# A change to a kernel

A Trainium2 kernel in raw Bass for eight cores. Each change is traced through the code before it is run; then its result is given, and at the end why.

## The inputs

From the reference program:

~~~python
kernel_name = 'mk_conv_seq_d2_conv_nchw192_9d1003'
~~~

The reference program's inputs, by name, type and shape, before any split over the cores:

~~~text
x: float32 [4, 192, 128, 128]
L0_conv_g1: float32 [192]
L0_conv_b1: float32 [192]
L0_conv_w_qkv: float32 [576, 192, 1, 1]
L0_conv_w_dw: float32 [576, 1, 3, 3]
L0_conv_temp: float32 [6, 1, 1]
L0_conv_w_head: float32 [6, 6, 3, 3]
L0_conv_w_proj: float32 [192, 192, 1, 1]
L0_conv_g2: float32 [192]
L0_conv_b2: float32 [192]
L0_conv_w_fc1: float32 [384, 192]
L0_conv_b_fc1: float32 [384]
L0_conv_w_fc2: float32 [192, 384]
L0_conv_b_fc2: float32 [192]
L0_conv_w_sa: float32 [1, 192, 3, 3]
L0_conv_b_sa: float32 [1]
L1_conv_ln_w: float32 [192]
L1_conv_ln_b: float32 [192]
L1_conv_in_proj_w: float32 [384, 192]
L1_conv_conv_w: float32 [192, 1, 3, 3]
L1_conv_conv_b: float32 [192]
L1_conv_x_proj_w: float32 [4, 20, 192]
L1_conv_dt_proj_w: float32 [4, 192, 12]
L1_conv_dt_proj_b: float32 [4, 192]
L1_conv_A_log: float32 [4, 192, 4]
L1_conv_Ds: float32 [4, 192]
L1_conv_out_norm_w: float32 [192]
L1_conv_out_norm_b: float32 [192]
L1_conv_out_proj_w: float32 [192, 192]
~~~

## The kernel

This version passes the check below. Parts that the changes do not touch are left out, as marked.

~~~python
import concourse.bass as bass
from concourse import mybir
from contextlib import ExitStack
import numpy as np
FP32 = mybir.dt.float32
BF16 = mybir.dt.bfloat16
FP32R = mybir.dt.float32r
ALU = mybir.AluOpType
ACT = mybir.ActivationFunctionType
AXX = mybir.AxisListType.X
B, C, HH, WW = 1, 192, 128, 128
CORES, IMAGES = 8, 4
L = HH * WW
P = 96
ROWS = 4
NPX = ROWS * WW
CHUNKS = HH // ROWS
HEADS, HD = 6, 32
HID = 384
TAPS = [(dy, dx) for dy in range(3) for dx in range(3)]
PLANE = (HH + 2) * (WW + 2)
LN_EPS = 1e-5
DMA = 16
# ... lines 24 to 29 left out
        self.pairs = b * (CHUNKS // 2) + self.half
# ... lines 31 to 33 left out
        self.is_first = known and self.s == 0
        self.is_real = not known or 0 <= self.s < CHUNKS
        self.is_last = known and self.s == CHUNKS
        self.is_convolved = self.is_real or self.is_last
    def back(self, k):
        return Chunk(self.b, self.j, self.i - k)
# ... lines 40 to 52 left out
def attention_statistics(nc, d):
    with ExitStack() as ctx:
        def sb(name, shape, dt=FP32):
            return ctx.enter_context(nc.sbuf_tensor("a_" + name, shape, dt))
        def ps(name, shape):
            return ctx.enter_context(nc.psum_tensor("a_" + name, shape, FP32))
# ... lines 59 to 61 left out
        def sem(name):
            sems.append(nc.alloc_semaphore("a_" + name))
            return sems[-1]
        PRODS = 6
        mean_w = sb("mean_w", [P, P])
        ones = sb("ones", [P, P])
        ident = sb("ident", [P, P])
# ... lines 69 to 75 stand in the diff
        head_mask = sb("head_mask", [P, 2, 3, C])
        head_conv = sb("head_conv", [P, 2, 3, C])
        consts = sb("consts", [P, 2])
        x_sum = sb("x_sum", [P, NPX])
        sq_sum = sb("sq_sum", [P, NPX])
# ... lines 81 to 95 stand in the diff
        qkt = sb("qkt", [128, ROWS, 2, 2, P])
        gs = sb("gs", [P, 2, HD])
# ... lines 98 to 100 left out
        nk = sb("nk", [P, 2, HD])
        nqs = sb("nqs", [P, 2])
        nks = sb("nks", [P, 2, HD])
        s_pad = sb("s_pad", [P, 2, HD + 2])
        mx = sb("mx", [P, 2])
        ex = sb("ex", [P, 2, HD])
        sm = sb("sm", [P, 2])
# ... lines 108 to 119 stand in the diff
        end_loaded = sem("end_loaded")
        v_prep = sem("v_prep")
# ... lines 122 to 124 left out
        v_stored = [sem(f"v_stored{p}") for p in range(2)]
        border_zero = sem("border_zero")
        square_seq = sem("square_seq")
        k_squared = sem("k_squared")
# ... lines 129 to 133 left out
        xc_ready = sem("xc_ready")
        sq_ready = sem("sq_ready")
# ... lines 136 to 142 stand in the diff
        zero_row_ready = sem("zero_row_ready")
        zeros_ready = sem("zeros_ready")
        carried = sem("carried")
        raw_ready = sem("raw_ready")
# ... lines 147 to 163 stand in the diff
        x1v = d["x1"].rearrange("b (h p) n -> b p h n", h=2)
        vv = d["v"].rearrange("b (h p) n -> b p h n", h=2)
# ... lines 166 to 168 left out
        def _(sp):
# ... lines 170 to 173 left out
            def store_x1(k):
                sp.wait_ge(x1_ready, k.q + 1)
                sp.dma_start(x1v[k.b, :, :, bass.ds(k.s * NPX, NPX)], x1[k.p][:]).then_inc(x1_stored[k.p], DMA)
            def store_v(k):
                sp.wait_ge(qkv_evac, k.q * 6 + 6)
                px = bass.ds((k.s * ROWS + 1) * WW, NPX)
                sp.dma_start(vv[k.b, :, :, px], v_raw[k.p][:]).then_inc(v_stored[k.p], DMA)
# ... lines 181 to 204 left out
            for dst, src in loads:
                sp.dma_start(dst[:], src).then_inc(w_loaded, DMA)
            for dst, src in end_loads:
                sp.dma_start(dst[:], src).then_inc(end_loaded, DMA)
            sp.wait_ge(zero_row_ready, 1)
            for row in (0, HH + 1):
                for h in range(2):
                    sp.dma_start(vv[0, :, h, row * WW:(row + 1) * WW], zeros[:]).then_inc(border_zero, DMA)
# ... lines 213 to 216 left out
            for p in range(2):
                sp.wait_ge(v_stored[p], DMA * B * CHUNKS // 2)
            sp.wait_ge(mt_stored, DMA * B)
        @block.gpsimd
        def _(pool):
# ... lines 222 to 231 left out
            last.then_inc(w_ready, 1)
            def clear(rows):
                z = zeros[:, None, None, :].to_broadcast(rows.shape)
                nc.gpsimd.tensor_tensor(rows, z, z, ALU.add).then_inc(zeros_ready, 1)
            def sum_x(k):
                pool.wait_ge(x_loaded[k.p], (k.pairs + 1) * DMA)
                pool.wait_ge(mu_ready, k.q)
                nc.gpsimd.tensor_tensor(x_sum[:], x_in[k.p][:, 0], x_in[k.p][:, 1], ALU.add).then_inc(x_summed, 1)
            def sum_squares(k):
                pool.wait_ge(sq_ready, k.q + 1)
                pool.wait_ge(var_ready, k.q)
                nc.gpsimd.tensor_tensor(sq_sum[:], sq[:, 0], sq[:, 1], ALU.add).then_inc(sq_summed, 1)
            def start(b):
                pool.wait_ge(zero_row_ready, 1)
                pool.wait_ge(img_done, b)
                clear(raw[0][:, :, 0:2, 1:WW + 1])
            def add(k, t):
# ... lines 249 to 265 stand in the diff
                if k.back(1).is_real:
                    sum_squares(k.back(1))
                if k.back(3).is_convolved:
                    for t in range(1, 9):
                        add(k.back(3), t)
# ... lines 271 to 312 stand in the diff
                mu = stat_ps[:].unsqueeze(1).broadcast_to([P, 2, NPX])
                nc.vector.tensor_tensor(xc[k.p][:], x_in[k.p][:], mu, ALU.subtract).then_inc(xc_ready, 1)
# ... lines 315 to 342 stand in the diff
                    nc.vector.tensor_tensor(head_w[:, :, 3 * dx:3 * dx + 3, :], head_w[:, :, 3 * dx:3 * dx + 3, :],
                                            head_mask[:], ALU.mult).then_inc(v_prep, 1)
                dve.wait_ge(v_prep, 3)
                hw = head_w[:].rearrange("p h (x y) c -> p h x y c", x=3)
                for h in range(2):
                    nc.vector.tensor_tensor(head_conv[:, h], hw[:, h, :, 0, :], hw[:, h, :, 1, :], ALU.add).then_inc(v_prep, 1)
                dve.wait_ge(v_prep, 5)
                for h in range(2):
                    last = nc.vector.tensor_tensor(head_conv[:, h], head_conv[:, h], hw[:, h, :, 2, :], ALU.add)
                last.then_inc(head_ready, 1)
            def end(b):
                prepare_head()
                n = [0]
                def link(ins):
                    n[0] += 1
                    ins.then_inc(fin_v, 1)
# ... lines 359 to 361 left out
                dve.wait_ge(gram_done, (b + 1) * (CHUNKS + 1))
                dve.wait_ge(k_squared, (b + 1) * (CHUNKS + 1))
# ... lines 364 to 400 left out
                for h in range(2):
                    for j in range(3):
                        r = slice(32 * j, 32 * j + 32)
                        last = nc.vector.tensor_scalar(attn_bd[r, h, r], ex[r, h], sm[r, h:h + 1], None, ALU.mult)
# ... lines 405 to 407 left out
                dve.wait_ge(mt_stored, b * DMA)
                nc.vector.tensor_copy(mt[:], mt_ps).then_inc(img_done, 1)
# ... lines 410 to 458 stand in the diff
                chunk, tap = divmod(k.c * PTAPS + t - PRODS, PTAPS)
# ... lines 460 to 472 stand in the diff
                        act.wait_ge(square_seq, k.c * 2 + h)
                    ins = nc.scalar.activation(k_squares[:, rows], kc[k.p][:, h, rows], ACT.Square,
                                               accum_out=k_sums[:, h, k.c:k.c + 1])
                    ins.then_inc(square_seq, 1)
# ... lines 477 to 518 stand in the diff
                nc.scalar.activation(nqs[:], nq[:], ACT.Sqrt, bias=consts[:, 1:2])
                nc.scalar.activation(nks[:], nk[:], ACT.Sqrt, bias=consts[:, 1:2]).then_inc(fin_s, 1)
                nc.scalar.preload_act_table_set("natural_log_exp_and_others")
                act.wait_ge(fin_v, b * FIN_V + 14)
                for h in range(2):
                    last = nc.scalar.activation(ex[:, h], conv_ps[:, h], ACT.Exp, bias=mx[:, h:h + 1],
                                                accum_out=sm[:, h:h + 1])
                last.then_inc(fin_s, 1)
            nc.scalar.preload_act_table_set("natural_log_exp_and_others")
# ... lines 528 to 580 stand in the diff
                nc.tensor.matmul(stat_ps[:], mean_w[:], sq_sum[:], start=True, stop=True).then_inc(var_ready, 1)
# ... lines 582 to 603 stand in the diff
                    last = nc.tensor.matmul(nk_ps[:, h], ones[:], dk[:, h], start=True, stop=True)
                last.then_inc(fin_t, 1)
# ... lines 606 to 608 left out
                for o in range(2):
                    for n, (h, dx) in enumerate((h, dx) for h in range(2) for dx in range(3)):
                        last = nc.tensor.matmul(conv_ps[:, o], head_conv[:, h, dx, o * P:(o + 1) * P],
                                                s_pad[:, h, dx:dx + HD], start=(n == 0), stop=(n == 5))
# ... lines 613 to 618 left out
def attention_and_mlp(nc, d):
    with ExitStack() as ctx:
        def sb(name, shape, dt=FP32):
            return ctx.enter_context(nc.sbuf_tensor("b_" + name, shape, dt))
        def ps(name, shape):
            return ctx.enter_context(nc.psum_tensor("b_" + name, shape, FP32))
# ... lines 625 to 627 left out
        def sem(name):
            sems.append(nc.alloc_semaphore("b_" + name))
            return sems[-1]
# ... lines 631 to 636 stand in the diff
        w2_high, w2_low = sb("w2_high", [128, 3, C], FP32R), sb("w2_low", [128, 3, C], FP32R)
        w2 = sb("w2", [128, 3, C])
        b2 = sb("b2", [P, 2])
        wsa = sb("wsa", [P, 2, 9])
        consts = sb("consts", [P, 2])
        zeros = sb("zeros", [9 * PLANE // 1300, 1300])
        mt = sb("mt", [P, 2, C])
        x1 = [sb(f"x1{p}", [P, 2, NPX]) for p in range(2)]
        wdw = sb("wdw", [P, 6, 9])
        raw = [sb(f"raw{p}", [P, 2, ROWS + 2, WW + 2]) for p in range(2)]
        prod = [sb(f"prod{i}", [P, ROWS, WW]) for i in range(PRODS)]
        v = [sb(f"v{p}", [P, 2, ROWS, WW]) for p in range(2)]
        x2 = [sb(f"x2{p}", [P, 2, NPX]) for p in range(2)]
# ... lines 650 to 654 left out
        rstd = sb("rstd", [P, 2, NPX])
# ... lines 656 to 661 left out
        o_ps = ps("o_ps", [P, 2, NPX])
        stat_ps = ps("stat_ps", [P, NPX])
# ... lines 664 to 666 left out
        w_loaded = sem("w_loaded")
        w_ready = sem("w_ready")
# ... lines 669 to 674 left out
        conv_seq = sem("conv_seq")
        prod_ready = sem("prod_ready")
        add_seq = sem("add_seq")
# ... lines 678 to 680 left out
        x2_ready = sem("x2_ready")
# ... lines 682 to 685 left out
        ln_done = sem("ln_done")
        r_ready = sem("r_ready")
        xr_done = sem("xr_done")
# ... lines 689 to 697 left out
        y_ready = sem("y_ready")
# ... lines 699 to 705 stand in the diff
        class Turn:
            def __init__(self, j, i, b=0):
                self.j, self.i, self.p, self.b = j, i, i % 2, b
                self.q = 2 * j + i
                self.pairs = j + i // 2
                known = isinstance(j, int)
                self.is_first = known and self.q == 0
                self.is_real = not known or 0 <= self.q < TOTAL
            def back(self, k):
                return Turn(self.j, self.i - k, self.b)
# ... lines 716 to 730 left out
        def _(sp):
            def load(b, s, p, waits=True):
                if waits:
                    sp.wait_ge(x2_ready, b * CHUNKS + s - 1)
                px = bass.ds(s * NPX, NPX)
                sp.dma_start(x1[p][:], x1v[b, :, :, px]).then_inc(xv_loaded[p], DMA)
# ... lines 737 to 740 left out
            def store_x2(b, s, p):
                sp.wait_ge(x2_ready, b * CHUNKS + s + 1)
                sp.dma_start(x2v[b, :, :, bass.ds(s * NPX, NPX)], x2[p][:]).then_inc(x2_stored[p], DMA)
# ... lines 744 to 795 left out
        def _(pool):
# ... lines 797 to 811 left out
            def add(k, t):
                pool.wait_ge(prod_ready, k.q * PTAPS + t + 1)
                if t == 1:
                    if k.q >= 2:
                        pool.wait_ge(o_ready, k.q - 1)
                    first = prod[(k.q * PTAPS) % PRODS][:]
                else:
                    pool.wait_ge(add_seq, k.q * PSUMS + t - 1)
                    first = v[k.p][:, 1]
                nc.gpsimd.tensor_tensor(v[k.p][:, 1], first, prod[(k.q * PTAPS + t) % PRODS][:], ALU.add).then_inc(add_seq, 1)
# ... lines 822 to 836 left out
        def _(dve):
            dve.wait_ge(w_loaded, DMA * len(loads))
            dve.wait_ge(w_ready, 1)
            nc.vector.tensor_copy(w1_high[:], w1[:])
            nc.vector.tensor_copy(w2_high[:], w2[:]).then_inc(w_high, 1)
            dve.wait_ge(w_high, 1)
            nc.vector.tensor_tensor(w1_low[:], w1[:], w1_high[:].bitcast(FP32), ALU.subtract)
            nc.vector.tensor_tensor(w2_low[:], w2[:], w2_high[:].bitcast(FP32), ALU.subtract).then_inc(w_split, 1)
            def center(k):
                dve.wait_ge(mu_ready, k.q + 1)
                dve.wait_ge(x2_ready, k.q + 1)
                dve.wait_ge(xg_ready, k.q)
                mu = stat_ps[:].unsqueeze(1).broadcast_to([P, 2, NPX])
                nc.vector.tensor_tensor(xn[k.p][:], x2[k.p][:], mu, ALU.subtract).then_inc(xc_ready, 1)
            def add_x1(k):
                dve.wait_ge(xv_loaded[k.p], (k.pairs + 1) * IN_DMAS * DMA)
                dve.wait_ge(o_ready, k.q + 1)
# ... lines 854 to 860 stand in the diff
                r = rstd[:, 1:2, :].broadcast_to([P, 2, NPX])
                nc.vector.tensor_tensor(xn[k.p][:], xn[k.p][:], r, ALU.mult).then_inc(xr_done, 1)
                dve.wait_ge(xr_done, k.q + 1)
                for h in range(2):
                    last = nc.vector.tensor_scalar(xg[k.p][:, h], xn[k.p][:, h], ln_gb[:, h, 0:1], ln_gb[:, h, 1:2],
                                                   ALU.mult, ALU.add)
# ... lines 867 to 885 left out
            def conv(k, lo, hi):
                if not k.is_real:
                    return
                for t in range(lo, hi):
                    dy, dx = TAPS[t]
                    window = raw[k.p][:, 0, dy:dy + ROWS, dx:dx + WW]
                    w = wdw[:, 4, t:t + 1]
                    if t == 0:
                        dve.wait_ge(xv_loaded[k.p], (k.pairs + 1) * IN_DMAS * DMA)
                        if k.q >= 2:
                            dve.wait_ge(o_ready, k.q - 1)
                        ins = nc.vector.tensor_scalar(v[k.p][:, 0], window, w, None, ALU.mult)
                    else:
                        dve.wait_ge(conv_seq, k.q * VTAPS + t)
                        ins = nc.vector.scalar_tensor_tensor(v[k.p][:, 0], window, w, v[k.p][:, 0], ALU.mult, ALU.add)
                    ins.then_inc(conv_seq, 1)
# ... lines 902 to 929 left out
        def _(act):
# ... lines 931 to 953 left out
            def products(k, lo, hi):
                if not k.is_real:
                    return
                for t in range(lo, hi):
                    if t == 0:
                        act.wait_ge(xv_loaded[k.p], (k.pairs + 1) * IN_DMAS * DMA)
                    chunk, tap = divmod(k.q * PTAPS + t - PRODS, PTAPS)
                    if chunk >= 0:
                        act.wait_ge(add_seq, chunk * PSUMS + max(tap, 1))
                    dy, dx = TAPS[t]
                    nc.scalar.activation(prod[(k.q * PTAPS + t) % PRODS][:], raw[k.p][:, 1, dy:dy + ROWS, dx:dx + WW],
                                         ACT.Identity, scale=wdw[:, 5, t:t + 1], bias=consts[:, 1:2]).then_inc(prod_ready, 1)
# ... lines 966 to 1054 left out
def gate_and_scan_inputs(nc, d):
    with ExitStack() as ctx:
        def sb(name, shape, dt=FP32):
            return ctx.enter_context(nc.sbuf_tensor("c_" + name, shape, dt))
        def ps(name, shape):
            return ctx.enter_context(nc.psum_tensor("c_" + name, shape, FP32))
# ... lines 1061 to 1063 left out
        def sem(name):
            sems.append(nc.alloc_semaphore("c_" + name))
            return sems[-1]
        mean_w = sb("mean_w", [P, P])
        ones = sb("ones", [P, P])
        ln_gb = sb("ln_gb", [P, 2, 2])
# ... lines 1070 to 1074 left out
        consts = sb("consts", [P, 2])
        b_half = sb("b_half", [P, 1])
        bias_in = sb("bias_in", [P, 4])
        x2 = [sb(f"x2{p}", [P, 2, NPX]) for p in range(2)]
# ... lines 1079 to 1087 left out
        prod = [sb(f"prod{p}", [P, 2, ROWS, WW]) for p in range(2)]
        rstd = sb("rstd", [P, 2, NPX])
        raw = [sb(f"raw{p}", [P, 2, ROWS + 2, WW + 2]) for p in range(2)]
# ... lines 1091 to 1101 left out
        w_loaded = sem("w_loaded")
        w_ready = sem("w_ready")
# ... lines 1104 to 1107 left out
        bias_ready = sem("bias_ready")
# ... lines 1109 to 1111 left out
        prod_ready = sem("prod_ready")
# ... lines 1113 to 1122 left out
        ln_done = sem("ln_done")
        r_ready = sem("r_ready")
# ... lines 1125 to 1130 left out
        carried = sem("carried")
        raw_ready = sem("raw_ready")
        conv_seq = sem("conv_seq")
# ... lines 1134 to 1138 left out
        VTAPS = 16
        loads = [(ln_gb, d["ln3_gb"]), (w_in, d["w_in"]), (cw, d["cw"]), (cb, d["cb"]), (w_x, d["w_x"]), (b_sa, d["b_sa"])]
# ... lines 1141 to 1144 left out
        def _(sp):
# ... lines 1146 to 1166 left out
            def store_u(k):
                lo, hi = 1 if k.is_first else 0, 1 if k.is_last else ROWS
# ... lines 1169 to 1270 left out
        def _(dve):
# ... lines 1272 to 1279 left out
            def conv(k, lo, hi):
                if lo == 0:
                    dve.wait_ge(raw_ready, k.c + 1)
                    dve.wait_ge(u_ready, k.c - 1) if not k.is_first else dve.wait_ge(u_ready, k.c)
                for i in range(lo, hi):
                    (dy, dx), h, t = TAPS[i // 2], i % 2, i // 2
                    window = raw[k.p][:, h, dy:dy + ROWS, dx:dx + WW]
                    w = cw[:, h, t:t + 1]
                    if t == 0:
                        ins = nc.vector.tensor_scalar(acc[k.p][:, h], window, w, None, ALU.mult)
                    else:
                        dve.wait_ge(conv_seq, k.c * VTAPS + i - 1)
                        ins = nc.vector.scalar_tensor_tensor(acc[k.p][:, h], window, w, acc[k.p][:, h], ALU.mult, ALU.add)
                    ins.then_inc(conv_seq, 1)
# ... lines 1294 to 1311 left out
            def step(k):
                now, older = k.back(1), k.back(3)
# ... lines 1314 to 1325 left out
        def _(act):
# ... lines 1327 to 1344 left out
            def rows_above(k):
                if k.is_first:
                    act.wait_ge(zeros_ready, k.b * 2 + 1)
                    return
                act.wait_ge(conv_seq, k.back(1).c * VTAPS)
                act.wait_ge(prod_ready, k.back(1).c)
                act.wait_ge(raw_ready, k.c)
                nc.scalar.copy(raw[k.p][:, :, 0:2, 1:WW + 1],
                               raw[1 - k.p][:, :, ROWS:ROWS + 2, 1:WW + 1]).then_inc(carried, 1)
                if k.is_last:
                    act.wait_ge(zeros_ready, k.b * 2 + 2)
                    act.wait_ge(carried, (k.b + 1) * CHUNKS)
                    act.sem_inc(raw_ready, 1)
# ... lines 1358 to 1423 left out
            def project(k, outs):
                pe.wait_ge(xg_ready, k.q + 1)
                for t in outs:
                    if t == 0:
                        pe.wait_ge(x_evac, k.q * 2)
                    if t == 2:
                        pe.wait_ge(z_ready, k.q)
                    for h in range(2):
                        last = nc.tensor.matmul(xz_ps[t][:], w_in[:, h, P * t:P * t + P], xg[k.p][:, h],
                                                start=(h == 0), stop=(h == 1))
                    last.then_inc(xz_ready, 1)
# ... lines 1435 to 1474 left out
        def sb(name, shape, dt=FP32):
            return ctx.enter_context(nc.sbuf_tensor("t_" + name, shape, dt))
# ... lines 1477 to 1479 left out
        def sem(name):
            sems.append(nc.alloc_semaphore("t_" + name))
            return sems[-1]
# ... lines 1483 to 1502 left out
        turned = sem("turned")
# ... lines 1504 to 1545 left out
            def turn(n):
                columns = rows[BY_COL:2 * BY_COL, :].rearrange("p (h w) -> p w h", w=STRIP)
                nc.vector.tensor_copy(cut(flat[BY_COL:2 * BY_COL, :], n).rearrange("p (w h) -> p w h", h=HH),
                                      columns[:, n * STEP_COLS:(n + 1) * STEP_COLS, :]).then_inc(by_col, 1)
# ... lines 1550 to 1575 left out
LANES = 128
# ... lines 1577 to 1588 left out
        self.first = k == order[0]
# ... lines 1590 to 1622 left out
    tiles = [[(True, False, 0, False, forward), (True, True, 1, False, forward)],
             [(False, False, 2, True, backward), (False, True, 1, False, forward),
              (False, True, 3, True, backward), (False, False, 0, False, range(OUT_UNITS))]]
# ... lines 1626 to 1630 left out
        x.gives, x.begun, x.added, x.products = gives, begun, added, products
        x.row, x.slot = row, row % ROW_DEPTH
# ... lines 1633 to 1644 left out
        def sb(name, shape, dt=FP32):
            return ctx.enter_context(nc.sbuf_tensor("d_" + name, shape, dt))
        def ps(name, shape):
            return ctx.enter_context(nc.psum_tensor("d_" + name, shape, FP32))
# ... lines 1649 to 1651 left out
        def sem(name):
            sems.append(nc.alloc_semaphore("d_" + name))
            return sems[-1]
# ... lines 1655 to 1663 left out
        ident = sb("ident", [LANES, LANES])
# ... lines 1665 to 1691 left out
        w_loaded = sem("w_loaded")
# ... lines 1693 to 1700 left out
        raw_ready = sem("raw_ready")
# ... lines 1702 to 2123 left out
        def sb(name, shape, dt=FP32):
            return ctx.enter_context(nc.sbuf_tensor("e_" + name, shape, dt))
        def ps(name, shape):
            return ctx.enter_context(nc.psum_tensor("e_" + name, shape, FP32))
# ... lines 2128 to 2130 left out
        def sem(name):
            sems.append(nc.alloc_semaphore("e_" + name))
            return sems[-1]
        mean_w = sb("mean_w", [P, P])
        ln_gb = sb("ln_gb", [P, 2, 2])
        w_out = sb("w_out", [P, 2, C])
        consts = sb("consts", [P, 2])
# ... lines 2138 to 2147 left out
        rstd = sb("rstd", [P, 2, NPX])
        stat_ps = [ps(f"stat_ps{i}", [P, NPX]) for i in range(2)]
        o_ps = [ps(f"o_ps{p}", [P, 2, NPX]) for p in range(2)]
        w_loaded = sem("w_loaded")
        w_ready = sem("w_ready")
# ... lines 2153 to 2160 left out
        ln_done = sem("ln_done")
        r_ready = sem("r_ready")
# ... lines 2163 to 2168 left out
        loads = [(ln_gb, d["ln4_gb"]), (w_out, d["w_out"])]
# ... lines 2170 to 2178 left out
            def back(self, k):
                return Chunk(self.j, self.i - k)
# ... lines 2181 to 2204 left out
            def turn(b, j, i, more):
                store(b, j * DEEP + i, i)
                for load, ahead in ((load_zx, DEEP), (load_y, 2 * DEEP - 1)):
                    s, p = j * DEEP + i + ahead, (i + ahead) % DEEP
                    if not isinstance(j, int) or s < CHUNKS:
                        load(b, s, p)
                    elif more:
                        load(b + 1, s - CHUNKS, p)
# ... lines 2213 to 2310 left out
            def project(k, o):
                if o == 0:
                    pe.wait_ge(yz_ready, k.q + 1)
                    if not k.is_first:
                        pe.wait_ge(out_ready, k.q - 1)
                for h in range(2):
                    last = nc.tensor.matmul(o_ps[k.i % 2][:, o], w_out[:, h, P * o:P * o + P], yz[k.p][:, h],
                                            start=(h == 0), stop=(h == 1))
                if o == 1:
                    last.then_inc(o_ready, 1)
# ... lines 2321 to 2338 left out
def layout(inputs):
    a = {k: np.asarray(v) for k, v in inputs.items()}
    C, P = 192, 96
# ... lines 2342 to 2453 left out
~~~

## The check

Each version is built for the chip and then run in the instruction-level simulator with its race detector on. The run must end, and the outputs must be finite and agree with the reference within bounds. A version can fail by a data race, a semaphore race, a deadlock, NaN or inf, wrong values, a read of memory that it has not written, or a refusal by the build. The simulator fills memory that was never written with NaN and refuses most reads of bytes that still belong to an earlier tile.

## Change 1, to the kernel above

~~~diff
--- before.py
+++ after.py
@@ -69,7 +69,7 @@
         ln_gb = sb("ln_gb", [P, 2, 2])
         wqkv = sb("wqkv", [P, 2, 3 * C])
         wdw = sb("wdw", [P, 6, 9])
-        qdiag = sb("qdiag", [P, 9, P])
+        qkv_bias = sb("qkv_bias", [P, 6])
         wproj = sb("wproj", [P, 2, C])
         temp = sb("temp", [P, 2])
         head_w = sb("head_w", [P, 2, 9, C])
@@ -81,15 +81,14 @@
         x_in = [sb(f"x_in{p}", [P, 2, NPX]) for p in range(2)]
         xc = [sb(f"xc{p}", [P, 2, NPX]) for p in range(2)]
         sq = sb("sq", [P, 2, NPX])
-        rstd = sb("rstd", [P, 2, NPX])
+        log_var = sb("log_var", [P, NPX])
         x1 = [sb(f"x1{p}", [P, 2, NPX]) for p in range(2)]
         raw = [sb(f"raw{p}", [P, 4, ROWS + 2, WW + 2]) for p in range(2)]
         v_raw = [sb(f"v_raw{p}", [P, 2, NPX]) for p in range(2)]
         zeros = sb("zeros", [P, WW])
-        prod = [sb(f"prod{i}", [P, ROWS + 2, WW]) for i in range(PRODS)]
-        qc = [sb(f"qc{p}", [P, ROWS + 2, WW]) for p in range(2)]
+        prod = [sb(f"prod{i}", [P, ROWS, WW]) for i in range(PRODS)]
+        qc = [sb(f"qc{p}", [P, 2, ROWS, WW]) for p in range(2)]
         kc = [sb(f"kc{p}", [P, 2, ROWS, WW]) for p in range(2)]
-        q_low = [sb(f"q_low{p}", [P, 1, WW]) for p in range(2)]
         k_squares = sb("k_squares", [P, ROWS, WW])
         k_sums = sb("k_sums", [P, 2, CHUNKS + 1])
         k_sum = sb("k_sum", [P, 2])
@@ -108,12 +107,12 @@
         attn_bd = sb("attn_bd", [P, 2, P])
         mt = sb("mt", [P, 2, C])
         stat_ps = ps("stat_ps", [P, NPX])
-        kt_ps = ps("kt_ps", [128, 2, 2, P])
+        turn_ps = ps("turn_ps", [128, 2, 2, P])
         qkv_ps = [ps(f"qkv_ps{p}", [P, NPX]) for p in range(2)]
-        qt_ps = [ps(f"qt_ps{p}", [128, 2, 2, P]) for p in range(2)]
-        gram_ps = ps("gram_ps", [P, 2, 512])
+        acc_ps = [ps(f"acc_ps{h}", [P, ROWS, WW]) for h in range(3)]
+        gram_ps = ps("gram_ps", [P, 2, 2 * P])
         nk_ps = stat_ps[:, 0:2 * P].rearrange("p (h d) -> p h d", h=2)
-        conv_ps = kt_ps[0:P, 0, 0, 0:2 * HD].rearrange("p (h d) -> p h d", h=2)
+        conv_ps = turn_ps[0:P, 0, 0, 0:2 * HD].rearrange("p (h d) -> p h d", h=2)
         mt_ps = qkv_ps[0][:, 0:2 * C].rearrange("p (h d) -> p h d", h=2)
         w_loaded = sem("w_loaded")
         w_ready = sem("w_ready")
@@ -136,7 +135,6 @@
         var_ready = sem("var_ready")
         ln_done = sem("ln_done")
         r_ready = sem("r_ready")
-        xr_done = sem("xr_done")
         x1_ready = sem("x1_ready")
         qkv_ready = sem("qkv_ready")
         qkv_evac = sem("qkv_evac")
@@ -147,17 +145,16 @@
         conv_seq = sem("conv_seq")
         prod_ready = sem("prod_ready")
         add_seq = sem("add_seq")
-        q_row_ready = sem("q_row_ready")
-        qt_ready = sem("qt_ready")
-        qt_evac = sem("qt_evac")
-        kt_ready = sem("kt_ready")
-        kt_evac = sem("kt_evac")
+        bias_ready = sem("bias_ready")
+        bias_taken = sem("bias_taken")
+        turned = sem("turned")
+        turn_evac = sem("turn_evac")
         gram_done = sem("gram_done")
         fin_v = sem("fin_v")
         fin_s = sem("fin_s")
         fin_t = sem("fin_t")
         FIN_V, FIN_S, FIN_T = 16, 2, 3
-        VTAPS, PTAPS, PSUMS = 27, 9, 8
+        VTAPS, PTAPS, PSUMS, TURNS = 27, 9, 8, 4
         loads = [(ident, d["ident"][0:P, 0:P]), (wdw, d["wdw"]), (ln_gb, d["ln1_gb"]), (wqkv, d["wqkv"])]
         end_loads = [(wproj, d["wproj"]), (temp, d["temp"]), (head_w, d["head_w"]), (head_mask, d["head_mask"])]
         xv = d["x"].rearrange("b (h p) n -> b p h n", h=2)
@@ -249,17 +246,16 @@
                 pool.wait_ge(prod_ready, k.c * PTAPS + t + 1)
                 if t == 1:
                     if k.c >= 2:
-                        pool.wait_ge(qt_ready, k.c * 2 - 2)
+                        pool.wait_ge(turned, (k.c - 1) * TURNS)
                     first = prod[(k.c * PTAPS) % PRODS][:]
                 else:
                     pool.wait_ge(add_seq, k.c * PSUMS + t - 1)
-                    first = qc[k.p][:]
-                nc.gpsimd.tensor_tensor(qc[k.p][:], first, prod[(k.c * PTAPS + t) % PRODS][:], ALU.add).then_inc(add_seq, 1)
+                    first = qc[k.p][:, 1]
+                nc.gpsimd.tensor_tensor(qc[k.p][:, 1], first, prod[(k.c * PTAPS + t) % PRODS][:], ALU.add).then_inc(add_seq, 1)
             def step(k):
                 if isinstance(k.j, int) and k.s == CHUNKS + 2:
                     pool.wait_ge(conv_seq, k.back(3).c * VTAPS)
                     pool.wait_ge(prod_ready, k.back(3).c * PTAPS)
-                    pool.wait_ge(q_row_ready, k.back(3).c)
                     clear(raw[0][:, :, 2:3, 1:WW + 1])
                 if k.is_real:
                     sum_x(k)
@@ -271,42 +267,27 @@
             image_loop(pool, step, LATE, start)
         @block.vector
         def _(dve):
-            dve.wait_ge(w_loaded, DMA * len(loads))
-            for t in range(9):
-                last = nc.vector.tensor_scalar(qdiag[:, t, :], ident[:], wdw[:, 0, t:t + 1], None, ALU.mult)
-            last.then_inc(w_ready, 1)
-            dve.wait_ge(w_ready, 2)
-            def conv(k, tiles, op0, row=0):
-                done = k.c * VTAPS + op0
-                for t, (dy, dx) in enumerate(TAPS):
-                    for h, (src, out) in enumerate(tiles):
-                        window = raw[k.p][:, src, dy + row:dy + ROWS, dx:dx + WW]
+            dve.wait_ge(bias_ready, 1)
+            nc.vector.tensor_copy(qkv_bias[:], acc_ps[0][:, 0, 0:6]).then_inc(bias_taken, 1)
+            def conv(k, lo, hi):
+                if lo == 0:
+                    dve.wait_ge(raw_ready, k.c + 1)
+                    if k.c >= 2:
+                        dve.wait_ge(turned, (k.c - 1) * TURNS)
+                        dve.wait_ge(k_squared, k.c - 1)
+                tiles = ((2, kc[k.p][:, 0]), (3, kc[k.p][:, 1]), (0, qc[k.p][:, 0]))
+                for t in range(lo, hi):
+                    dy, dx = TAPS[t]
+                    for n, (src, out) in enumerate(tiles):
+                        window = raw[k.p][:, src, dy:dy + ROWS, dx:dx + WW]
                         w = wdw[:, src, t:t + 1]
                         if t == 0:
-                            ins = nc.vector.tensor_scalar(out, window, w, None, ALU.mult)
+                            ins = nc.vector.tensor_scalar(acc_ps[n][:], window, w, None, ALU.mult)
                         else:
-                            dve.wait_ge(conv_seq, done + len(tiles) * (t - 1) + h + 1)
-                            ins = nc.vector.scalar_tensor_tensor(out, window, w, out, ALU.mult, ALU.add)
+                            dve.wait_ge(conv_seq, k.c * VTAPS + 3 * (t - 1) + n + 1)
+                            ins = nc.vector.scalar_tensor_tensor(out if t == 8 else acc_ps[n][:], window, w,
+                                                                 acc_ps[n][:], ALU.mult, ALU.add)
                         ins.then_inc(conv_seq, 1)
-            def carry(k):
-                if k.is_first:
-                    return
-                dve.wait_ge(conv_seq, k.back(1).c * VTAPS)
-                dve.wait_ge(q_row_ready, k.back(1).c)
-                dve.wait_ge(prod_ready, k.back(1).c * PTAPS)
-                dve.wait_ge(raw_ready, k.c)
-                nc.vector.tensor_copy(raw[k.p][:, :, 0:2, 1:WW + 1],
-                                      raw[1 - k.p][:, :, ROWS:ROWS + 2, 1:WW + 1]).then_inc(carried, 1)
-            def conv_k(k):
-                dve.wait_ge(raw_ready, k.c + 1)
-                if k.c >= 2:
-                    dve.wait_ge(kt_ready, k.c * 2 - 2)
-                    dve.wait_ge(k_squared, k.c - 1)
-                conv(k, [(2, kc[k.p][:, 0]), (3, kc[k.p][:, 1])], 0)
-            def conv_q(k):
-                if k.c >= 2:
-                    dve.wait_ge(qt_ready, k.c * 2 - 2)
-                conv(k, [(0, q_low[k.p][:])], 18, 3)
             def center(k):
                 dve.wait_ge(mu_ready, k.q + 1)
                 dve.wait_ge(x1_ready, k.q)
@@ -315,28 +296,23 @@
             def normalize(k):
                 dve.wait_ge(r_ready, k.q + 1)
                 dve.wait_ge(xc_ready, k.q + 1)
-                r = rstd[:, 1:2, :].broadcast_to([P, 2, NPX])
-                nc.vector.tensor_tensor(xc[k.p][:], xc[k.p][:], r, ALU.mult).then_inc(xr_done, 1)
-                dve.wait_ge(xr_done, k.q + 1)
                 dve.wait_ge(x1_stored[k.p], k.pairs * DMA)
                 if not k.is_first:
                     dve.wait_ge(qkv_ready, k.q * 6 - 6)
                 for h in range(2):
-                    last = nc.vector.tensor_scalar(x1[k.p][:, h], xc[k.p][:, h], ln_gb[:, h, 0:1], ln_gb[:, h, 1:2],
-                                                   ALU.mult, ALU.add)
+                    last = nc.vector.scalar_tensor_tensor(x1[k.p][:, h], xc[k.p][:, h], ln_gb[:, h, 0:1], stat_ps[:],
+                                                          ALU.mult, ALU.mult)
                 last.then_inc(x1_ready, 1)
             def step(k):
                 now, older = k.back(1), k.back(3)
                 if now.is_real:
                     center(now)
-                if k.back(2).is_convolved:
-                    carry(k.back(2))
                 if older.is_convolved:
-                    conv_k(older)
+                    conv(older, 0, 6)
                 if now.is_real:
                     normalize(now)
                 if older.is_convolved:
-                    conv_q(older)
+                    conv(older, 6, 9)
             def prepare_head():
                 dve.wait_ge(end_loaded, DMA * len(end_loads))
                 for dx in range(3):
@@ -410,49 +386,50 @@
             image_loop(dve, step, LATE, end=end)
         @block.scalar
         def _(act):
-            act.wait_ge(w_ready, 2)
+            act.wait_ge(w_ready, 1)
+            act.wait_ge(w_loaded, DMA * len(loads))
+            act.wait_ge(bias_taken, 1)
             def square(k):
                 act.wait_ge(xc_ready, k.q + 1)
                 act.wait_ge(sq_summed, k.q)
                 nc.scalar.activation(sq[:], xc[k.p][:], ACT.Square).then_inc(sq_ready, 1)
             def deviation(k):
                 act.wait_ge(var_ready, k.q + 1)
-                act.wait_ge(xr_done, k.q)
-                nc.scalar.activation(rstd[:, 0], stat_ps[:], ACT.Ln, bias=consts[:, 0:1]).then_inc(ln_done, 1)
+                nc.scalar.activation(log_var[:], stat_ps[:], ACT.Ln, bias=consts[:, 0:1]).then_inc(ln_done, 1)
                 act.wait_ge(ln_done, k.q + 1)
-                nc.scalar.activation(rstd[:, 1], rstd[:, 0], ACT.Exp, scale=-0.5, bias=consts[:, 1:2]).then_inc(r_ready, 1)
+                nc.scalar.activation(stat_ps[:], log_var[:], ACT.Exp, scale=-0.5, bias=consts[:, 1:2]).then_inc(r_ready, 1)
             def rows_above(k):
                 if k.is_first:
                     act.wait_ge(zeros_ready, k.b * 2 + 1)
+                    return
+                act.wait_ge(conv_seq, k.back(1).c * VTAPS)
+                act.wait_ge(prod_ready, k.back(1).c * PTAPS)
+                act.wait_ge(raw_ready, k.c)
+                nc.scalar.copy(raw[k.p][:, :, 0:2, 1:WW + 1],
+                               raw[1 - k.p][:, :, ROWS:ROWS + 2, 1:WW + 1]).then_inc(carried, 1)
                 if k.is_last:
                     act.wait_ge(zeros_ready, k.b * 2 + 2)
                     act.wait_ge(carried, (k.b + 1) * CHUNKS)
                     act.sem_inc(raw_ready, 1)
-            def take_qkv(k, tiles):
-                if 0 in tiles:
-                    if k.c >= 2:
-                        act.wait_ge(conv_seq, (k.c - 1) * VTAPS)
-                        act.wait_ge(q_row_ready, k.c - 1)
-                        act.wait_ge(carried, k.c - 1)
-                for t in tiles:
-                    act.wait_ge(qkv_ready, k.q * 6 + t + 1)
-                    if t < 4:
-                        nc.scalar.copy(raw[k.p][:, t, 2:ROWS + 2, 1:WW + 1],
-                                       qkv_ps[t % 2][:].rearrange("p (r w) -> p r w", w=WW)).then_inc(qkv_evac, 1)
-                    else:
-                        act.wait_ge(v_stored[k.p], k.pairs * DMA)
-                        nc.scalar.copy(v_raw[k.p][:, t - 4], qkv_ps[t % 2][:]).then_inc(qkv_evac, 1)
-                    if t == 3:
-                        act.wait_ge(qkv_evac, k.q * 6 + 4)
-                        act.wait_ge(carried, k.c)
-                        act.sem_inc(raw_ready, 1)
-            def take_q(k, i):
-                act.wait_ge(gram_done, k.c)
-                act.wait_ge(qt_ready, k.c * 2 + i + 1)
-                nc.scalar.copy(qkt[:, 2 * i:2 * i + 2, :, 0, :], qt_ps[i][:]).then_inc(qt_evac, 1)
-            def take_k(k, i):
-                act.wait_ge(kt_ready, k.c * 2 + i + 1)
-                nc.scalar.copy(qkt[:, 2 * i:2 * i + 2, :, 1, :], kt_ps[:]).then_inc(kt_evac, 1)
+            def take_qkv(k, t):
+                act.wait_ge(qkv_ready, k.q * 6 + t + 1)
+                if t < 4:
+                    nc.scalar.activation(raw[k.p][:, t, 2:ROWS + 2, 1:WW + 1],
+                                         qkv_ps[t % 2][:].rearrange("p (r w) -> p r w", w=WW), ACT.Identity,
+                                         bias=qkv_bias[:, t:t + 1]).then_inc(qkv_evac, 1)
+                else:
+                    act.wait_ge(v_stored[k.p], k.pairs * DMA)
+                    nc.scalar.activation(v_raw[k.p][:, t - 4], qkv_ps[t % 2][:], ACT.Identity,
+                                         bias=qkv_bias[:, t:t + 1]).then_inc(qkv_evac, 1)
+                if t == 3:
+                    act.wait_ge(qkv_evac, k.q * 6 + 4)
+                    act.wait_ge(carried, k.c)
+                    act.sem_inc(raw_ready, 1)
+            def take_turned(k, i, of_k):
+                if i == 0 and not of_k:
+                    act.wait_ge(gram_done, k.c)
+                act.wait_ge(turned, k.c * TURNS + 2 * i + of_k + 1)
+                nc.scalar.copy(qkt[:, 2 * i:2 * i + 2, :, of_k, :], turn_ps[:]).then_inc(turn_evac, 1)
             def product(k, t):
                 if t == 0:
                     act.wait_ge(raw_ready, k.c + 1)
@@ -460,13 +437,10 @@
                 if chunk >= 0:
                     act.wait_ge(add_seq, chunk * PSUMS + max(tap, 1))
                 dy, dx = TAPS[t]
-                out = prod[(k.c * PTAPS + t) % PRODS]
-                nc.scalar.activation(out[:, 0:ROWS], raw[k.p][:, 1, dy:dy + ROWS, dx:dx + WW], ACT.Identity,
-                                     scale=wdw[:, 1, t:t + 1], bias=consts[:, 1:2])
-                nc.scalar.activation(out[:, ROWS:ROWS + 2], raw[k.p][:, 0, dy + 1:dy + 3, dx:dx + WW], ACT.Identity,
-                                     scale=wdw[:, 0, t:t + 1], bias=consts[:, 1:2]).then_inc(prod_ready, 1)
+                nc.scalar.activation(prod[(k.c * PTAPS + t) % PRODS][:], raw[k.p][:, 1, dy:dy + ROWS, dx:dx + WW], ACT.Identity,
+                                     scale=wdw[:, 1, t:t + 1], bias=consts[:, 1:2]).then_inc(prod_ready, 1)
             def square_k(k):
-                act.wait_ge(conv_seq, k.c * VTAPS + 18)
+                act.wait_ge(conv_seq, (k.c + 1) * VTAPS)
                 rows = slice(1 if k.is_first else 0, 1 if k.is_last else ROWS)
                 for h in range(2):
                     if k.c or h:
@@ -477,42 +451,42 @@
                 act.wait_ge(square_seq, k.c * 2 + 2)
                 act.sem_inc(k_squared, 1)
             def step(k):
-                older = k.back(3)
+                newer, older, oldest = k.back(2), k.back(3), k.back(4)
                 def products(lo, hi):
                     for n in range(lo, hi):
                         if older.is_convolved:
                             product(older, n)
-                def take(tiles):
-                    if k.back(2).is_real:
-                        take_qkv(k.back(2), tiles)
-                def take_turned(i):
-                    if k.back(4).is_convolved:
-                        take_q(k.back(4), i)
-                        take_k(k.back(4), i)
+                def take(t):
+                    if newer.is_real:
+                        take_qkv(newer, t)
+                def turned_rows(i, of_k):
+                    if oldest.is_convolved:
+                        take_turned(oldest, i, of_k)
                 products(0, 1)
                 if k.back(1).is_real:
                     square(k.back(1))
-                if k.back(2).is_convolved:
-                    rows_above(k.back(2))
-                take([0])
+                if newer.is_convolved:
+                    rows_above(newer)
+                turned_rows(0, 0)
+                take(0)
                 products(1, 2)
-                take([1])
+                take(1)
                 products(2, 3)
-                take([2])
+                turned_rows(0, 1)
                 if k.back(1).is_real:
                     deviation(k.back(1))
-                take([3])
+                take(2)
                 products(3, 4)
-                take([4])
-                products(4, 5)
-                take([5])
-                products(5, 6)
-                take_turned(0)
+                take(3)
+                turned_rows(1, 0)
+                products(4, 6)
+                take(4)
+                turned_rows(1, 1)
                 products(6, 7)
-                take_turned(1)
+                take(5)
                 products(7, 9)
-                if older.is_convolved:
-                    square_k(older)
+                if oldest.is_convolved:
+                    square_k(oldest)
             def end(b):
                 nc.scalar.preload_act_table_set("sqrt_and_others")
                 act.wait_ge(fin_v, b * FIN_V + 6)
@@ -528,53 +502,43 @@
             image_loop(act, step, LATE, end=end)
         @block.tensor
         def _(pe):
-            pe.wait_ge(w_ready, 2)
+            pe.wait_ge(w_ready, 1)
             pe.wait_ge(w_loaded, DMA * len(loads))
-            def q_row(k):
-                pe.wait_ge(raw_ready, k.c + 1)
-                if k.c:
-                    pe.wait_ge(qt_evac, k.c * 2 - 1)
-                for t, (dy, dx) in enumerate(TAPS):
-                    last = nc.tensor.matmul(qt_ps[0][:, 0, 0], raw[k.p][:, 0, dy, dx:dx + WW],
-                                            qdiag[:, t], start=(t == 0), stop=(t == 8))
-                last.then_inc(q_row_ready, 1)
-            def q_transpose(k, i):
-                pe.wait_ge(qt_evac, k.c * 2)
-                pe.wait_ge(add_seq, (k.c + 1) * PSUMS)
-                nc.tensor.transpose(qt_ps[i][:, 1 - i, 0], qc[k.p][:, ROWS + i], ident[:])
-                for r in range(2):
-                    last = nc.tensor.transpose(qt_ps[i][:, r, 1], qc[k.p][:, 2 * i + r], ident[:])
-                if i == 1:
+            for t in range(6):
+                for h in range(2):
+                    last = nc.tensor.matmul(acc_ps[0][:, 0, t:t + 1], wqkv[:, h, t * P:(t + 1) * P], ln_gb[:, h, 1:2],
+                                            start=(h == 0), stop=(h == 1))
+            last.then_inc(bias_ready, 1)
+            def turn(k, i, of_k):
+                if of_k or i:
                     pe.wait_ge(conv_seq, (k.c + 1) * VTAPS)
-                    last = nc.tensor.transpose(qt_ps[i][:, 1, 0], q_low[k.p][:, 0], ident[:])
-                last.then_inc(qt_ready, 1)
-            def k_transpose(k, i):
-                pe.wait_ge(conv_seq, k.c * VTAPS + 18)
-                pe.wait_ge(kt_evac, k.c * 2 + i)
+                else:
+                    pe.wait_ge(add_seq, (k.c + 1) * PSUMS)
+                    pe.wait_ge(conv_seq, (k.c + 1) * VTAPS)
+                pe.wait_ge(turn_evac, k.c * TURNS + 2 * i + of_k)
+                source = kc if of_k else qc
                 for r in range(2):
                     for h in range(2):
-                        last = nc.tensor.transpose(kt_ps[:, r, h], kc[k.p][:, h, 2 * i + r], ident[:])
-                last.then_inc(kt_ready, 1)
+                        last = nc.tensor.transpose(turn_ps[:, r, h], source[k.p][:, h, 2 * i + r], ident[:])
+                last.then_inc(turned, 1)
             def gram(k):
-                pe.wait_ge(qt_evac, k.c * 2 + 2)
-                pe.wait_ge(kt_evac, k.c * 2 + 2)
+                pe.wait_ge(turn_evac, (k.c + 1) * TURNS)
                 rows = range(1 if k.is_first else 0, 1 if k.is_last else ROWS)
                 for n, r in enumerate(rows):
                     for h in range(2):
-                        last = nc.tensor.matmul(gram_ps[:, h, 0:2 * P], qkt[:, r, h, 0], qkt[:, r, h],
-                                                start=k.is_first and n == 0, stop=True, skip_group_check=True)
+                        last = nc.tensor.matmul(gram_ps[:, h], qkt[:, r, h, 0], qkt[:, r, h],
+                                                start=k.is_first and n == 0 and h == 0, stop=True, skip_group_check=True)
                 last.then_inc(gram_done, 1)
-            def qkv(k, tiles):
+            def qkv(k, t):
                 pe.wait_ge(x1_ready, k.q + 1)
-                for t in tiles:
-                    pe.wait_ge(qkv_evac, k.q * 6 + t - 1 if t >= 2 else k.q * 6)
-                    for h in range(2):
-                        last = nc.tensor.matmul(qkv_ps[t % 2][:], wqkv[:, h, t * P:(t + 1) * P], x1[k.p][:, h],
-                                                start=(h == 0), stop=(h == 1))
-                    last.then_inc(qkv_ready, 1)
+                pe.wait_ge(qkv_evac, k.q * 6 + t - 1 if t >= 2 else k.q * 6)
+                for h in range(2):
+                    last = nc.tensor.matmul(qkv_ps[t % 2][:], wqkv[:, h, t * P:(t + 1) * P], x1[k.p][:, h],
+                                            start=(h == 0), stop=(h == 1))
+                last.then_inc(qkv_ready, 1)
             def mean(k):
                 pe.wait_ge(x_summed, k.q + 1)
-                pe.wait_ge(r_ready, k.q)
+                pe.wait_ge(x1_ready, k.q)
                 nc.tensor.matmul(stat_ps[:], mean_w[:], x_sum[:], start=True, stop=True).then_inc(mu_ready, 1)
             def variance(k):
                 pe.wait_ge(sq_summed, k.q + 1)
@@ -582,22 +546,28 @@
             def start(b):
                 pe.wait_ge(img_done, b)
             def step(k):
-                if k.back(2).is_real:
-                    qkv(k.back(2), range(0, 3))
+                newer, oldest = k.back(2), k.back(4)
+                def project(*tiles):
+                    if newer.is_real:
+                        for t in tiles:
+                            qkv(newer, t)
+                def turn_rows(i, of_k):
+                    if oldest.is_convolved:
+                        turn(oldest, i, of_k)
+                turn_rows(0, 0)
+                project(0, 1)
+                turn_rows(0, 1)
                 if k.back(1).is_real:
                     variance(k.back(1))
-                if k.back(2).is_real:
-                    qkv(k.back(2), range(3, 6))
+                project(2, 3)
+                turn_rows(1, 0)
+                project(4)
+                turn_rows(1, 1)
+                project(5)
+                if oldest.is_convolved:
+                    gram(oldest)
                 if k.is_real:
                     mean(k)
-                if k.back(4).is_convolved:
-                    for i in range(2):
-                        q_transpose(k.back(4), i)
-                        k_transpose(k.back(4), i)
-                if k.back(3).is_convolved:
-                    q_row(k.back(3))
-                if k.back(4).is_convolved:
-                    gram(k.back(4))
             def end(b):
                 pe.wait_ge(fin_v, b * FIN_V + 2)
                 for h in range(2):
@@ -631,6 +601,7 @@
         PRODS, VTAPS, PTAPS, PSUMS, IN_DMAS = 6, 9, 9, 8, 3
         mean_w = sb("mean_w", [P, P])
         ln_gb = sb("ln_gb", [P, 2, 2])
+        ln1_gb = sb("ln1_gb", [P, 2, 2])
         w1 = sb("w1", [P, 2, HID])
         b1 = sb("b1", [128, 3])
         w1_high, w1_low = sb("w1_high", [P, 2, HID], FP32R), sb("w1_low", [P, 2, HID], FP32R)
@@ -699,7 +670,7 @@
         y_gelu = sem("y_gelu")
         taps_ready = sem("taps_ready")
         taps_copied = sem("taps_copied")
-        loads = [(ln_gb, d["ln2_gb"]), (w1, d["w1"]), (b1, d["b1"]), (w2, d["w2"]), (b2, d["b2"]), (wsa, d["wsa"]), (wdw, d["wdw"])]
+        loads = [(ln_gb, d["ln2_gb"]), (ln1_gb, d["ln1_gb"]), (w1, d["w1"]), (b1, d["b1"]), (w2, d["w2"]), (b2, d["b2"]), (wsa, d["wsa"]), (wdw, d["wdw"])]
         x1v, vv, x2v, yv = (d[k].rearrange("b (h p) n -> b p h n", h=2) for k in ("x1", "v", "x2", "y"))
         planes = d["planes"][:, 0:9 * PLANE].rearrange("b (t r c) -> b t r c", t=9, c=WW + 2)
         TOTAL = B * CHUNKS
@@ -854,7 +825,10 @@
                 dve.wait_ge(x2_stored[k.p], k.pairs * DMA)
                 if not k.is_first:
                     dve.wait_ge(x2_summed, k.q - 1)
-                nc.vector.tensor_tensor(x2[k.p][:], x1[k.p][:], o_ps[:], ALU.add).then_inc(x2_ready, 1)
+                for h in range(2):
+                    last = nc.vector.scalar_tensor_tensor(x2[k.p][:, h], x1[k.p][:, h], ln1_gb[:, h, 1:2], o_ps[:, h],
+                                                          ALU.add, ALU.add)
+                last.then_inc(x2_ready, 1)
             def normalize(k):
                 dve.wait_ge(r_ready, k.q + 1)
                 dve.wait_ge(xc_ready, k.q + 1)
~~~

### Trace

1. Hunks in order.
   - `qdiag` goes and `qkv_bias` [96,6] comes. `rstd` becomes `log_var`. `prod` shrinks to 4 rows, `qc` becomes [P,2,4,128], and `q_low` goes.
   - PSUM: `turn_ps`, three `acc_ps`, and a narrower `gram_ps`.
   - Semaphores: `xr_done`, `q_row_ready`, `qt_*` and `kt_*` go. `bias_ready`, `bias_taken`, `turned` and `turn_evac` come, with TURNS=4.
   - Pool: `add` targets `qc[:,1]` and waits on `turned`; one wait before the late clear goes.
   - DVE: takes the bias, runs three convolutions in PSUM, and `normalize` becomes one pass reading `stat_ps`. `carry` goes.
   - ACT: `rows_above` now copies, the projections are evacuated with a bias, and the Exp writes `stat_ps`.
   - PE: bias matmuls, `turn`, a new `gram` start flag, and a new step order.
   - Second part: `ln1_gb` is loaded and added in `add_x1`.

2. Space. PSUM: stat 2048 B, turn 2·2·96·4=1536 B, qkv 2×2048, acc 3×2048, gram 2·192·4=1536 B. At one bank each for stat, turn and gram, plus 2 and 3, that is 8 banks, as many as before (1+1+2+2+2). SBUF in part a: -3456+24-2048-6144+2048-1024, a net shrink. Part b grows by 16 B. It fits.

3. Start-up. PE waits `w_ready` 1 and all of `w_loaded`. It runs 12 matmuls into `acc_ps[0][:, 0, t:t+1]`. The `start=(h == 0)` for t=1 clears the bank's bits but not data, and t=0's group is already complete, so its sum survives. `w_ready` is now incremented only by the pool's `last.then_inc(w_ready, 1)`, and PE, ACT and DVE (through PE) need 1. DVE waits `bias_ready` and copies; ACT waits `bias_taken`. Does DVE still see `wdw`, `ln_gb` and the raw borders written? `bias_ready` follows PE's two waits, so yes.

4. Algebra. x1 is now xc·gamma·r, with no beta. The projection bias is wqkv transposed times beta, added in all six `take_qkv` tiles before padding matters; padded columns and cleared rows stay zero, as a zero-padded convolution wants. The residual gets beta back through `ln1_gb[:, h, 1:2]`. `len(loads)` grows with it, so DVE's first wait covers the load. x1 readers beyond `add_x1` in left-out lines cannot be checked.

5. stat_ps chain. `mean` → `center` reads → `xc_ready` → square → `sq_summed` → `variance`. Then Ln waits `var_ready`. Exp waits `ln_done` and writes `stat_ps` as fp32, which is legal for ACT. DVE waits `r_ready` and reads it as its one PSUM input. The next `mean` waits `x1_ready, k.q`, after that read. Can the next Ln overwrite `log_var` under the previous Exp? `var_ready` for q+1 follows mean, x1_ready and r_ready, so the Exp has finished. `normalize` no longer writes `xc`, `rstd` is gone and the reuse of `stat_ps` waits on `x1_ready`, so dropping `xr_done` loses nothing.

6. DVE convolution. Op number is 27c+3t+n; its wait is 27c+3(t-1)+n+1, the count after the same n at t-1. For c=0, t=1, n=0 it waits 1; for t=8, n=2 it waits 24, op 23's completion. Each instruction has one SBUF window and, from t=1 on, one PSUM input. At t=8 the output goes to `kc` or `qc[:,0]`. The WAR on those is covered by `turned` ≥4(c-1), chunk c-2 turned, and `k_squared` ≥c-1. What about `acc_ps[n]`, read at t=8 of chunk c and written at t=0 of chunk c+1? There is no semaphore, but both are VectorE instructions in a strict FIFO; the Trainium skill's Vector page says the next op does not start until the pipe empties and limits its warning to read-after-write. The read precedes the write. No other engine touches those banks after `bias_taken`.

7. raw buffers. `rows_above(k)` waits conv_seq 27(c-1), i.e. chunks through c-2, the tenant of `raw[k.p]`, plus `prod_ready` 9(c-1) and `raw_ready` c. `take_qkv(k,0)` lost its own waits, but it follows this on the same ACT queue. Was the earlier carry out of `raw[k.p]` rows 4:6 complete? `raw_ready` c was raised after `act.wait_ge(carried, ...)` with c-1, so yes. For k=1 the thresholds are 0, 0, 1. For the last chunk c=32: pool clears row 2 of raw[0] at step 34 after conv_seq 31·27 and prod_ready 279; the copy writes rows 0:2 and the chunk-31 carry reads rows 4:6, disjoint. `raw_ready` reaches 33 after `carried` 32 and `zeros_ready` 2.

8. Pool and products. `add` t=1 waits `turned` 4(c-1), chunk c-2. Products wait on add_seq for the slot 6 back: t=0 needs chunk c-1, tap 3; t=8 needs chunk c, tap 2. The pool supplies these. Removing `q_row_ready` from the late clear matches the removed PE reader.

9. Transposes. `turn` waits `turn_evac` 4c+2i+of_k, so the single `turn_ps` bank is empty before each group. ACT waits `turned` one higher. The order on PE is (0,0),(0,1),(1,0),(1,1), matching the counts. `qkt` reuse is guarded by `gram_done` c at (0,0). Sources: add_seq and conv_seq (c+1)·27 cover both halves of `qc` and `kc`.

10. gram flags. Both h outputs lie in one bank now. `start` is true only for n=0, h=0 of the first chunk; it clears the whole bank's bits, so h=1's first matmul overwrites and later ones add. The PSUM page's idiom is exactly this, with disjoint columns. Rows are 1..3 first and 0 last. The end code that slices `gram_ps` is left out.

11. Deadlock, step i (middle).
   - PE: turn(i-4,0,0) needs conv(i-4), from DVE step i-1. project 0,1 need normalize(i-2), also i-1. turn(0,1) needs ACT's first take, placed before take(0).
   - ACT: take 0 and 1, turned (0,1), then deviation. PE's variance sits after turn(0,1), without needing later ACT work.
   - PE: project 2 and 3 need evac +1 and +2. turn(1,0) needs the (0,1) evacuation. project(4) needs take(2). turn(1,1) needs ACT's (1,0), which follows take(3), fed by project 3. project(5) needs take(3).
   - `gram` needs ACT's (1,1), which needs take(4) and products to t=5, all from chunk i-4 adds. `mean(i)` needs normalize(i-1), fed by deviation(i-1).
   - Pool: `sum_x(i)` needs mean(i-1). DVE: conv(i-3) needs turns and squares of i-5, from step i-1.
   
   No cycle. In steps 0 to 3 missing chunks are skipped on every engine alike.

12. End aliases. `conv_ps` lies in `turn_ps`, `nk_ps` in `stat_ps`, `mt_ps` in `qkv_ps[0]`. DVE's end waits gram_done 33, after all evacuations, and PE's end waits `fin_v`. `k_squared` still reaches 33 through `square_k(oldest)`, a depth that PE already used, so the drain covers it.

13. Weighing. No fault has been followed to a failure. The riskiest access is DVE accumulating in `acc_ps` across chunks, closed by `dve.wait_ge(conv_seq, k.c * VTAPS + 3 * (t - 1) + n + 1)` and VectorE's order for the reuse. Next is the shared gram bank, closed by `start=k.is_first and n == 0 and h == 0`. What remains is unseen lines. The forecast is a pass.

Verdict before the run: it passes the check (chance of passing: 82 in 100).

### Result

The version failed with a data race.

~~~text
RaceCondition: Single-core race (core 0)
WRITE(a_acc_ps0) without proper synchronization with prior op READ(a_acc_ps0) which is DVE instruction #35, but this WRITE is only synchronized with DVE instructions through #34.
Prior Instruction I-1341 : DVE TensorScalarPtr wait:S[a_conv_seq]>=22 out=[dt.float32@a_kc0_set:[[1024, 96], [1, 512]]] in=[dt.float32@a_raw0_set+1822:[[3120, 96], [130, 4], [1, 128]], dt.float32@a_wdw_set+26:[[54, 96], [1, 1]], dt.float32@a_acc_ps0_set:[[512, 96], [1, 512]]] op0=AluOpType.mult reverse0=False op1=AluOpType.add reverse1=False apply_transpose=False is_tensor_scalar_addr=False is_scalar_tensor_tensor=True is_tensor_tensor_scan=False negate_second_output=False  update:S[a_conv_seq]++1
Current Instruction I-1350 : DVE TensorScalarPtr wait:S[a_raw_ready]>=2 out=[dt.float32@a_acc_ps0_set:[[512, 96], [1, 512]]] in=[dt.float32@a_raw1_set+1560:[[3120, 96], [130, 4], [1, 128]], dt.float32@a_wdw_set+18:[[54, 96], [1, 1]]] op0=AluOpType.mult reverse0=False op1=AluOpType.bypass reverse1=False apply_transpose=False is_tensor_scalar_addr=False is_scalar_tensor_tensor=False is_tensor_tensor_scan=False negate_second_output=False  update:S[a_conv_seq]++1
~~~

## Trying a fix

The message reports write after read, both on DVE. Instruction #35 is chunk 0's op 24 (`t == 8`, n=0): it reads `acc_ps[0]`, writes `kc[0]` and waits `conv_seq` 3*7+0+1 = 22. The current write is chunk 1's `t == 0`, n=0, whose own wait is `raw_ready` 2. Op 26 waited 24, so ops 0 to 23 are known finished, through #34; ops 24 to 26 are not. The change made three undoubled `acc_ps` banks serve every chunk, where `kc` and `q_low` alternated. Step 6 saw this reuse and wrongly let queue order stand for completion. The repair can have the first taps of chunk c wait for all 27c operations. One wait in the `lo == 0` branch covers `acc_ps[0]`, `acc_ps[1]` and `acc_ps[2]`. Chunk 0's write after the bias copy is already ordered by `bias_taken`, ACT and `raw_ready`.

~~~diff
--- before.py
+++ after.py
@@ -273,4 +273,5 @@
                 if lo == 0:
                     dve.wait_ge(raw_ready, k.c + 1)
+                    dve.wait_ge(conv_seq, k.c * VTAPS)
                     if k.c >= 2:
                         dve.wait_ge(turned, (k.c - 1) * TURNS)
~~~

At chunk c, `conv_seq` 27c includes ops 24 to 26 of chunk c-1, the last readers of the three banks. Those operations were queued in `conv(older, 6, 9)` one step earlier, so the wait cannot deadlock; for chunk 0 it asks for 0. No count or space changes. The remaining risk is a second fault that the race hid, in the new PE order, the shared `gram_ps` bank or left-out lines at the end. The recounted waits there hold, so a pass is likely. Chance of passing: 84 in 100.

The patched version passed the check.

The run confirms that the single wait removes the race and that no second fault stood behind it; the patched version was not run on a chip. The patch cures the fault and keeps the accumulators in PSUM. It asks a little more than needed: the write for n=0 waits for 27c, though the last reader of `acc_ps[0]` is done at 27(c-1)+25. The write for n=1 needs 27(c-1)+26, and only the write for n=2 needs the full 27c.

## Why change 1 failed

The deciding rule comes from the message: the check wants a waited count or an explicit drain even between two DVE instructions, for a write after a read as well. For `k.c >= 2` the `turned` wait reaches only chunk c-2, and the ACT copy behind `raw_ready` waits only for `k.back(1).c * VTAPS`, which is 27(c-1), so the gap recurs at every chunk after the first. Before the change the alternating outputs were protected by `kt_ready`, `k_squared` and `qt_ready`.

On a chip, harm is unlikely. The PSUM page gives VectorE a strict FIFO queue. The Vector page measures only stale reads after writes, and says one intervening DVE op removes those. At least two ops stand between each read and its overwrite here. This order on a chip was not run.

The trace in hindsight. Step 6 named the exact pair and noted "There is no semaphore", then closed it with "both are VectorE instructions in a strict FIFO". It assumed that the check accepts queue order for a write after a read. It also leaned on the pipe-emptying sentence without that page's caveat that a next op which is not held starts earlier.

The printed code pointed the other way. The passing `conv` puts a DVE wait on `conv_seq` before every accumulation, and its DVE `carry` waits for `conv_seq` before overwriting rows that DVE itself had read. The accumulators in `acc_ps` have neither the alternation by chunk nor a wait that covers their reuse.

Step 13 named this as the riskiest access but cited a wait that stood only in the `else` branch, so it never ran at t=0, and for the reuse it repeated step 6's appeal to VectorE's order. Steps 5, 7 and 10 hold, and the patched version passed with their waits and flags unchanged.

To carry over. When a double-buffered accumulator becomes a single one, find the count that proves its last reader finished and check that the first overwrite of the next chunk is ordered after that count, by its own wait or an earlier one on its queue, even when both are on VectorE. A wait inside an `else` branch does not run on a pass that takes the other branch, which is then protected only as far as the earlier waits on its queue reach.
